# A change to a kernel

A Trainium2 kernel in raw Bass. Each change is traced through the code before it is run; then its result is given, and at the end why.

## The inputs

From the reference program:

~~~python
kernel_name = 'mk_adj_ffn_d1_adj_r2_e4d03a'
~~~

The reference program's inputs, by name, type and shape:

~~~text
x: float32 [16, 512, 256]
adj: float32 [16, 512, 512]
L0_gnn_W1: float32 [512, 256]
L0_gnn_b1: float32 [512]
L0_gnn_gamma: float32 [512]
L0_gnn_beta: float32 [512]
L0_gnn_W2: float32 [256, 512]
L0_gnn_b2: float32 [256]
L0_ffn_weight: float32 [256, 256]
~~~

## The kernel

This version passes the check below. Parts that the changes do not touch are left out, as marked.

~~~python
import concourse.bass as bass
from concourse import mybir
from concourse.alu_op_type import AluOpType as ALU
from contextlib import ExitStack
def adjacency_gnn_then_fp8_ffn(nc, x, adj, W1, b1, gamma, beta, W2, b2, ffn_w, out):
    FP32, FP16, BF16, U32 = mybir.dt.float32, mybir.dt.float16, mybir.dt.bfloat16, mybir.dt.uint32
    ACT = mybir.ActivationFunctionType
    AX = mybir.AxisListType
    PART = 128
    G, C, D = x.shape
    F = W1.shape[0]
    TILES, DT, FT = C // PART, D // PART, F // PART
    assert (TILES, DT, FT) == (4, 2, 4) and G >= 16 and W2.shape == (D, F) and ffn_w.shape == (D, D)
    PAIRS = TILES // 2
    SLOTS = 3
    ADDED = 9
    EPS = 1e-5
    FP8_MAX = 448.0
    AMAX_FLOOR = 1e-12
    SMALLEST = 1.2e-38
    M_SCALE = 64.0
    Z_DOWN = 1.0 / 16.0
    Z_SCALE = M_SCALE * Z_DOWN
    W_SCALE = 256.0
    X_SCALE = W_SCALE / F ** 0.5
    EXPONENT = 0x7F800000
    WEIGHT_FLOOR = 1e-30
    ROUND_FLOOR = 1.5 * 2.0 ** -6
    ROUND_SCALE = float(2 ** 20 - 1)
    ROUND_UP = float(2 ** 20)
    ROW_BOUND = 2.0 ** 17
    BIAS_BOUND = 2.0 ** -12
    BOUND_FLOOR = 1e-15
    W_PAD = 4
    U_STRIDE = D + 2
    x_dram = x.rearrange("g (p k) d -> g p k d", k=TILES)
    adj_dram = adj.rearrange("g (p k) e -> g p k e", k=TILES)
    out_dram = out.rearrange("g (p k) d -> g p k d", k=TILES)
    edge_w_dram = adj[:, 0, :]
    with ExitStack() as ctx:
        def sb(name, shape, dt):
            return ctx.enter_context(nc.sbuf_tensor(name, shape, dt))
        def sem(name):
            return ctx.enter_context(nc.semaphore(name))
        rows = sb("rows", [PART, 280], FP32)
        taken = [0]
        def small(*shape):
            size = 1
            for s in shape:
                size *= s
            at, taken[0] = taken[0], taken[0] + size
            part = rows[:, at:at + size]
            return part if len(shape) == 1 else part.rearrange("p (a b) -> p a b", b=shape[1])
        x1 = sb("x1", [PART, G, TILES, D], FP32)
        v = sb("v", [PART, G, TILES, D], FP32)
        w1_hi = sb("w1_hi", [PART, DT, F], FP16)
        w1_lo = sb("w1_lo", [PART, DT, F], FP16)
# ... lines 58 to 63 left out
        ident = sb("ident", [PART, PART], FP32)
        edge_w = sb("edge_w", [PART, TILES, G, W_PAD], BF16)
        H = [sb(f"H{s}", [PART, TILES, C], FP16) for s in range(SLOTS)]
        HT = [sb(f"HT{s}", [PART, TILES, TILES, PART], FP16) for s in range(SLOTS)]
        u = sb("u", [PART, TILES, D], FP32)
        u_hi = sb("u_hi", [PART, TILES, U_STRIDE], FP16)
# ... lines 70 to 75 left out
        r_parts = sb("r_parts", [PART, 2, TILES, F], FP16)
        r_hi, r_lo = r_parts[:, 0, :, :], r_parts[:, 1, :, :]
        rT_hi = sb("rT_hi", [PART, TILES, FT, PART], FP16)
        rT_lo = sb("rT_lo", [PART, TILES, FT, PART], FP16)
        adj_in = v[:, G - 2:G, :, :].rearrange("p g k d -> p (g k d)").rearrange("p (k e) -> p k e", k=TILES)
        squares = [part[:, k, :].bitcast(BF16) for part in (z_hi, z_lo) for k in range(DT)]
        xw = [rT_hi[:, 2 * q:2 * q + 2, :, :].rearrange("p t k c -> p (t k c)").bitcast(FP32) for q in range(PAIRS)]
        xw_hi, xw_lo = ([rT_lo[:, 2 * q + part, :, :].rearrange("p k c -> p (k c)") for q in range(PAIRS)] for part in range(2))
        minus_half, minus_one = small(TILES), small(TILES)
        eps_col, eps_f = small(TILES), small(TILES)
        act_gate, dve_gate = small(TILES), small(8)
        x_six, x_mv, x_var, x_rstd = small(TILES, 6), small(TILES, 2), small(TILES), small(TILES)
        count64, binv64, binv = small(TILES), small(TILES), [small(TILES) for p in range(2)]
        deg_safe, deg_inv = small(TILES), small(TILES)
        dinv_first, dinv1, dinv2 = small(TILES), small(TILES), [small(TILES) for p in range(2)]
        row_bound, h_scale, scale_sq, eps_row = small(TILES), small(TILES), small(TILES), small(TILES)
        h_sum, h_neg_mean, h_sq, h_var, h_rstd = small(TILES), small(TILES), small(TILES), small(TILES), small(TILES)
        v_six, v_mv = small(TILES, 6), small(TILES, 2)
        v_var, v_rstd, v_neg_mean, v_shift = small(TILES), small(TILES), small(TILES), small(TILES)
        v_amax, extremes = small(G), small(2, TILES)
        w_amax, w_amax_all, w_safe, w_pow2, w_inv, w_mul = small(4), small(4), small(4), small(4), small(4), small(4)
        dinv_mul, bias_mul, bias_col, bias_floor = small(2), small(1), small(DT), small(2)
        w2_sum, w2_neg_mean = small(DT), small(DT)
        ffn_scale = small(12)
        early_v = v[:, G - 8:G - 2, :, :].rearrange("p g k d -> p (g k d)")
# ... lines 101 to 115 left out
        psum = ctx.enter_context(nc.psum_tensor("banks", [PART, 8, 512], FP32))
        bank = [psum[:, i, :] for i in range(8)]
        def roles(n):
            p, d, z, w = [0, 1, 2, 3], 4, [5, 6], 7
            for _ in range(n):
                p, d, z, w = [z[1], w, p[0], d], p[1], [p[2], p[3]], z[0]
            return p, d, z, w
        def p_bank(n, j):
            return bank[roles(n)[0][j]]
        def d_bank(n):
            return bank[roles(n)[1]]
        def z_bank(n, k):
            return bank[roles(n)[2][k]]
        def xw_bank(n, q):
            p, d, z, w = roles(n)
            return bank[(w, p[0])[q]]
        def a_bank(n, t):
            p, d, z, w = roles(n)
            return bank[(p[1], p[2], p[3], z[0])[t]]
        def p2_bank(n, j):
            p, d, z, w = roles(n)
            return bank[(z[1], w, p[0] if n < G else z[0], d)[j]]
        def o_bank(n, t):
            p, d, z, w = roles(n)
            return bank[(p[1], p[2], p[3], z[0] if n < G else p[0])[t]]
# ... lines 141 to 155 left out
        ident_zero, ident_done, consts_done = sem("ident_zero"), sem("ident_done"), sem("consts_done")
        edge_rows_zero, edge_rows_T, edge_copied, edge_rest_done, edge_w_done, setup_vec = (
            sem("edge_rows_zero"), sem("edge_rows_T"), sem("edge_copied"), sem("edge_rest_done"), sem("edge_w_done"), sem("setup_vec"))
        w1_T, w1_hi_done, w1_done = sem("w1_T"), sem("w1_hi_done"), sem("w1_done")
        w2g_done, w2b_done, w2_sum_done, w2_mean_done, w2c_done, bias_col_done = (
            sem("w2g_done"), sem("w2b_done"), sem("w2_sum_done"), sem("w2_mean_done"), sem("w2c_done"), sem("bias_col_done"))
        amax_rows, amax_T, w2_amax_rows, w2_amax_T, scales_done, bias_floor_done = (
            sem("amax_rows"), sem("amax_T"), sem("w2_amax_rows"), sem("w2_amax_T"), sem("scales_done"), sem("bias_floor_done"))
        ffn_amax_row, base_second = sem("ffn_amax_row"), sem("base_second")
        w2_T, w2T_copied, w2_hi_done, w2_done, beta_w2_done = (
            sem("w2_T"), sem("w2T_copied"), sem("w2_hi_done"), sem("w2_done"), sem("beta_w2_done"))
        x_six_done, x_moments, x_var_done, x_rstd_done = sem("x_six_done"), sem("x_moments"), sem("x_var_done"), sem("x_rstd_done")
        u_done, u_hi_done, u_lo_done, base_half, base_done = (
            sem("u_done"), sem("u_hi_done"), sem("u_lo_done"), sem("base_half"), sem("base_done"))
        H_done = sem("H_done")
        p_psum, count_done, binv64_done, binv_done, m_hi_done, m_lo_done = (
            sem("p_psum"), sem("count_done"), sem("binv64_done"), sem("binv_done"), sem("m_hi_done"), sem("m_lo_done"))
        d_psum, deg_steps, dinv1_done, dinv2_done = sem("d_psum"), sem("deg_steps"), sem("dinv1_done"), sem("dinv2_done")
        row_bound_done, h_scale_done, scale_sq_done, eps_row_done = (
            sem("row_bound_done"), sem("h_scale_done"), sem("scale_sq_done"), sem("eps_row_done"))
        z_psum, z_hi_done, z_lo_done = sem("z_psum"), sem("z_hi_done"), sem("z_lo_done")
        xw_psum, xw_done, xw_hi_done, xw_lo_done = sem("xw_psum"), sem("xw_done"), sem("xw_hi_done"), sem("xw_lo_done")
        a_psum, a_done, relu_done, r_hi_done, r_lo_done = (
            sem("a_psum"), sem("a_done"), sem("relu_done"), sem("r_hi_done"), sem("r_lo_done"))
        mean_done, sq_done, h_var_done, h_rstd_done = sem("mean_done"), sem("sq_done"), sem("h_var_done"), sem("h_rstd_done")
# ... lines 181 to 192 left out
        def wait(eng, semaphore, count):
            if count > 0:
                eng.wait_ge(semaphore, count)
        def live(g):
            return 0 <= g < G
        def u_of(g):
            return v[:, g, :, :] if g < 2 else u[:, :, :]
        @block.sync
        def _(sp):
            def fetch_x(g):
                wait(sp, x_in[g % 4], 16 * (g // 4))
                sp.dma_start(x1[:, g, :, :], x_dram[g]).then_inc(x_in[g % 4], 16)
            def fetch_adj(g):
                wait(sp, H_done, g)
                sp.dma_start(adj_in, adj_dram[g]).then_inc(adj_fetched, 16)
            def transpose_mask(g):
                sp.wait_ge(H_done, g + 1)
                wait(sp, o_psum, TILES * (g - 2))
                sp.dma_start_transpose(HT[g % SLOTS][:, :, :, :].rearrange("p a b c -> p (a b) c"),
                                       H[g % SLOTS][:, :, :].rearrange("p a b -> p (a b)")).then_inc(HT_in[g % SLOTS], 16)
            def transpose_r_hi(g, t):
                sp.wait_ge(r_hi_done, TILES * g + t + 1)
                if t % 2 == 0:
                    wait(sp, xw_lo_done, PAIRS * (g - 1) + t // 2 + 1)
                sp.dma_start_transpose(rT_hi[:, t, :, :], r_hi[:, t, :]).then_inc(rT_hi_in[t], 16)
            def transpose_r_lo(g, t):
                sp.wait_ge(r_lo_done, TILES * g + t + 1)
                if t == 0:
                    wait(sp, p2_psum, TILES * g)
                sp.dma_start_transpose(rT_lo[:, t, :, :], r_lo[:, t, :]).then_inc(rT_lo_in[t], 16)
            def store_x1(g):
                sp.wait_ge(x1_done, TILES * (g + 1))
                sp.dma_start(out_dram[g], x1[:, g, :, :]).then_inc(x1_stored, 16)
            fetch_x(0)
            fetch_adj(0)
# ... lines 228 to 238 left out
            def transpose_r(g, t):
                transpose_r_hi(g, t)
                transpose_r_lo(g, t)
# ... lines 242 to 264 left out
            for g in range(ADDED, G):
                sp.wait_ge(out_done, g - ADDED + 1)
                sp.dma_start(out_dram[g], x1[:, g, :, :]).then_inc(out_stored, 16)
            sp.wait_ge(x1_stored, 16 * ADDED)
            sp.wait_ge(out_stored, 16 * (G - ADDED))
        @block.gpsimd
        def _(pool):
            nc.gpsimd.memset(ident[:, :], 0.0).then_inc(ident_zero, 1)
            pool.wait_ge(ident_zero, 1)
            nc.gpsimd.affine_select(out=ident[:, :], in_=ident[:, :], compare_op=ALU.not_equal, fill=1.0, base=0,
                                    pattern=[[-1, PART]], channel_multiplier=1).then_inc(ident_done, 1)
            nc.gpsimd.memset(minus_half[:, :], -0.5).then_inc(consts_done, 1)
            nc.gpsimd.memset(minus_one[:, :], -1.0).then_inc(consts_done, 1)
            nc.gpsimd.memset(eps_col[:, :], EPS).then_inc(consts_done, 1)
            nc.gpsimd.memset(eps_f[:, :], EPS * F).then_inc(consts_done, 1)
            nc.gpsimd.memset(u_hi[:, :, D:U_STRIDE], 1.0).then_inc(consts_done, 1)
            pool.wait_ge(consts_done, 5)
            def x_inverse_std(g):
                pool.wait_ge(x_moments, g + 1)
                nc.gpsimd.tensor_tensor(x_var[:, :], x_mv[:, :, 1], eps_col[:, :], ALU.add).then_inc(x_var_done, 1)
                pool.wait_ge(x_var_done, g + 1)
                nc.gpsimd.tensor_tensor(x_rstd[:, :], x_var[:, :], minus_half[:, :], ALU.pow).then_inc(x_rstd_done, 1)
            def u_low(g):
                pool.wait_ge(u_hi_done, g + 1)
                wait(pool, p_psum, TILES * g)
                nc.gpsimd.tensor_tensor(u_lo[:, :, :], u_of(g), u_hi[:, :, 0:D], ALU.subtract).then_inc(u_lo_done, 1)
            def base_first_half(g):
                if g == 0:
                    pool.wait_ge(b2_in, 16)
                nc.gpsimd.tensor_tensor(u_of(g), u_of(g), b2_all[:, :].unsqueeze(1).to_broadcast([PART, TILES, D]), ALU.add).then_inc(base_half, 1)
            def base_second_half(g):
                pool.wait_ge(base_half, max(g, 1))
                nc.gpsimd.tensor_tensor(x1[:, g, :, :], x1[:, g, :, :], u_of(g), ALU.add).then_inc(base_done, 1)
            def make_base(g):
                base_first_half(g)
                base_second_half(g)
            def row_scale(g):
                pool.wait_ge(dinv1_done, g + 1)
                if g == 0:
                    pool.wait_ge(bias_floor_done, 1)
                nc.gpsimd.tensor_scalar(row_bound[:, :], dinv1[:, :], ROW_BOUND, bias_floor[:, 1:2], ALU.mult, ALU.max).then_inc(row_bound_done, 1)
                pool.wait_ge(row_bound_done, g + 1)
                nc.gpsimd.tensor_tensor(h_scale[:, :], row_bound[:, :], minus_one[:, :], ALU.pow).then_inc(h_scale_done, 1)
# ... lines 308 to 310 left out
            def row_eps(g):
                nc.gpsimd.tensor_tensor(eps_row[:, :], scale_sq[:, :], eps_f[:, :], ALU.mult).then_inc(eps_row_done, 1)
            def h_inverse_std(g):
                pool.wait_ge(sq_done, TILES * (g + 1))
                pool.wait_ge(eps_row_done, g + 1)
                nc.gpsimd.tensor_tensor(h_var[:, :], h_sq[:, :], eps_row[:, :], ALU.add).then_inc(h_var_done, 1)
                pool.wait_ge(h_var_done, g + 1)
                nc.gpsimd.tensor_tensor(h_rstd[:, :], h_var[:, :], minus_half[:, :], ALU.pow).then_inc(h_rstd_done, 1)
            def v_inverse_std(g):
                pool.wait_ge(v_moments, g + 1)
                nc.gpsimd.tensor_tensor(v_var[:, :], v_mv[:, :, 1], eps_col[:, :], ALU.add).then_inc(v_var_done, 1)
                nc.gpsimd.tensor_scalar(v_neg_mean[:, :], v_mv[:, :, 0], -1.0, 0.0, ALU.mult, ALU.add).then_inc(v_var_done, 1)
                pool.wait_ge(v_var_done, 2 * (g + 1))
                nc.gpsimd.tensor_tensor(v_rstd[:, :], v_var[:, :], minus_half[:, :], ALU.pow).then_inc(v_rstd_done, 1)
                pool.wait_ge(v_rstd_done, g + 1)
                nc.gpsimd.tensor_tensor(v_shift[:, :], v_neg_mean[:, :], v_rstd[:, :], ALU.mult).then_inc(v_shift_done, 1)
            def xw_low(g, q):
                pool.wait_ge(xw_hi_done, PAIRS * g + q + 1)
                nc.gpsimd.tensor_tensor(xw_lo[q], xw[q], xw_hi[q], ALU.subtract).then_inc(xw_lo_done, 1)
            def r_low(g, t):
                pool.wait_ge(r_hi_done, TILES * g + t + 1)
                nc.gpsimd.tensor_tensor(r_lo[:, t, :], h[:, t, :], r_hi[:, t, :], ALU.subtract).then_inc(r_lo_done, 1)
            def edge_weight_parts():
                pool.wait_ge(edge_w_done, 1)
                nc.gpsimd.tensor_tensor(edge_rest, edge_cols, edge_w[:, :, :, 0], ALU.subtract).then_inc(edge_rest_done, 1)
                pool.wait_ge(edge_rest_done, 1)
                nc.gpsimd.tensor_copy(edge_w[:, :, :, 1], edge_rest).then_inc(edge_w_done, 1)
                pool.wait_ge(edge_w_done, 2)
                nc.gpsimd.tensor_tensor(edge_rest2, edge_rest, edge_w[:, :, :, 1], ALU.subtract).then_inc(edge_rest_done, 1)
                pool.wait_ge(edge_rest_done, 2)
                nc.gpsimd.tensor_copy(edge_w[:, :, :, 2], edge_rest2).then_inc(edge_w_done, 1)
            x_inverse_std(0)
            edge_weight_parts()
            u_low(0)
            pool.wait_ge(w2_in, 16)
            pool.wait_ge(gamma_in, 16)
            nc.gpsimd.tensor_tensor(w2g, w2_raw, gamma_row.unsqueeze(1).to_broadcast([PART, DT, F]), ALU.mult).then_inc(w2g_done, 1)
            pool.wait_ge(beta_in, 16)
            nc.gpsimd.tensor_tensor(w2b, w2_raw, beta_row.unsqueeze(1).to_broadcast([PART, DT, F]), ALU.mult).then_inc(w2b_done, 1)
            def step(n):
                if 1 < n < G:
                    make_base(n)
                if n == 0:
                    x_inverse_std(1)
                if live(n):
                    row_scale(n)
# ... lines 357 to 384 left out
            for n in range(G + 1):
# ... lines 386 to 392 left out
                if 0 <= n - 3 < ADDED:
                    pool.wait_ge(y_done, n - 2)
                    nc.gpsimd.dma_start(out_dram[n - 3], x1[:, n - 3, :, :], accum_op=ALU.add).then_inc(out_added, 16)
            pool.wait_ge(out_added, 16 * ADDED)
        @block.scalar
        def _(act):
# ... lines 399 to 401 left out
            nc.scalar.activation(act_gate[:, 0:1], ident[:, 0:1], ACT.Copy)
            def u_high(g):
                act.wait_ge(u_done, TILES * (g + 1))
                wait(act, p_psum, TILES * g)
                nc.scalar.activation(u_hi[:, :, 0:D], u_of(g), ACT.Copy).then_inc(u_hi_done, 1)
            def m_high(n, j):
                act.wait_ge(binv64_done, TILES * n + j + 1)
                nc.scalar.activation(m_hi[:, j, :], p_bank(n, j)[:, 0:D], ACT.Copy, scale=binv64[:, j:j + 1]).then_inc(m_hi_done, 1)
            def square(g, t):
                act.wait_ge(mean_done, g + 1)
                nc.scalar.activation(squares_first[t] if g == 0 else squares[t], h[:, t, :], ACT.Square, bias=h_neg_mean[:, t:t + 1],
                                     accum_out=h_sq[:, t:t + 1]).then_inc(sq_done, 1)
            def z_high(n, k):
                act.wait_ge(z_psum, DT * n + k + 1)
                nc.scalar.activation(z_hi[:, k, :], z_bank(n, k)[:, :], ACT.Copy, scale=Z_DOWN).then_inc(z_hi_done, 1)
            def normalise_v(g, t):
                act.wait_ge(v_shift_done, g + 1)
                nc.scalar.activation(v[:, g, t, :], x1[:, g, t, :], ACT.Identity,
                                     bias=v_shift[:, t:t + 1], scale=v_rstd[:, t:t + 1]).then_inc(v_done, 1)
            def xw_high(g, q):
                act.wait_ge(xw_done, TILES * g + 2 * q + 2)
                nc.scalar.activation(xw_hi[q], xw[q], ACT.Copy).then_inc(xw_hi_done, 1)
            def relu(n, t):
                act.wait_ge(h_scale_done, n + 1)
                act.wait_ge(a_done, TILES * n + t + 1)
                nc.scalar.activation(h[:, t, :], h[:, t, :], ACT.Relu, scale=h_scale[:, t:t + 1],
                                     accum_out=h_sum[:, t:t + 1]).then_inc(relu_done, 1)
            def r_high(n, t):
                act.wait_ge(relu_done, TILES * n + t + 1)
                nc.scalar.activation(r_hi[:, t, :], h[:, t, :], ACT.Copy).then_inc(r_hi_done, 1)
            def m2_high(n, j):
                act.wait_ge(p2_psum, TILES * (n - 1) + j + 1)
                nc.scalar.activation(m_hi[:, j, :], p2_bank(n, j)[:, 0:D], ACT.Copy, scale=binv[(n - 1) % 2][:, j:j + 1]).then_inc(m2_hi_done, 1)
            def negative_mean(n):
                act.wait_ge(relu_done, TILES * (n + 1))
                nc.scalar.activation(h_neg_mean[:, :], h_sum[:, :], ACT.Copy, scale=-1.0 / F).then_inc(mean_done, 1)
            def edge_weights():
                act.wait_ge(edge_rows_T, 1)
                edge_psum = edge_bank.rearrange("p (k c) -> p k c", k=TILES)[:, :, 0:G]
                nc.scalar.activation(edge_cols, edge_psum, ACT.Copy).then_inc(edge_copied, 1)
                act.wait_ge(edge_copied, 1)
                act.wait_ge(edge_rows_zero, 2)
                nc.scalar.activation(edge_w[:, :, :, 0], edge_cols, ACT.Copy).then_inc(edge_w_done, 1)
            def split_w1(k):
                act.wait_ge(scales_done, 1)
                act.wait_ge(w1_T, k + 1)
                nc.scalar.activation(w1_hi[:, k, :], w1T_banks[k], ACT.Copy, scale=w_mul[:, 0:1]).then_inc(w1_hi_done, 1)
            def sum_w2(o):
                act.wait_ge(w2g_done, 1)
                nc.scalar.activation(w2g[:, o, :], w2g[:, o, :], ACT.Copy, accum_out=w2_sum[:, o:o + 1]).then_inc(w2_sum_done, 1)
            def centre_w2():
                act.wait_ge(w2_sum_done, DT)
                nc.scalar.activation(w2_neg_mean[:, :], w2_sum[:, :], ACT.Copy, scale=-1.0 / F).then_inc(w2_mean_done, 1)
                act.wait_ge(w2_mean_done, 1)
                for o in range(DT):
                    nc.scalar.activation(w2g[:, o, :], w2g[:, o, :], ACT.Identity, bias=w2_neg_mean[:, o:o + 1]).then_inc(w2c_done, 1)
            def bias_through_w2(o):
                act.wait_ge(w2b_done, 1)
                nc.scalar.activation(w2b[:, o, :], w2b[:, o, :], ACT.Copy, accum_out=bias_col[:, o:o + 1]).then_inc(bias_col_done, 1)
            def evict_w2():
                for q in range(PAIRS):
                    act.wait_ge(w2_T, q + 1)
                    nc.scalar.activation(w2T_raw[:, 2 * q:2 * q + 2, :].rearrange("p k d -> p (k d)"), w2T_banks[q], ACT.Copy).then_inc(w2T_copied, 1)
            def split_w2():
                act.wait_ge(w2T_copied, PAIRS)
                act.wait_ge(scales_done, 2)
                nc.scalar.activation(w2_hi[:, :, :], w2T_raw, ACT.Copy, scale=w_mul[:, 1:2]).then_inc(w2_hi_done, 1)
            edge_weights()
            u_high(0)
            split_w1(0)
            def first_step():
                for j in range(TILES):
                    m_high(0, j)
                split_w1(1)
                z_high(0, 0)
                z_high(0, 1)
                sum_w2(0)
                sum_w2(1)
                centre_w2()
                bias_through_w2(0)
                u_high(1)
                relu(0, 0)
                r_high(0, 0)
                bias_through_w2(1)
                relu(0, 1)
                r_high(0, 1)
                evict_w2()
# ... lines 489 to 569 left out
            def ffn_abs(n):
                act.wait_ge(vT_psum, n + 1)
                wait(act, q_rounder_done, n - 1)
                nc.scalar.activation(q_abs[n % 2], vT_banks[n % 2].rearrange("p k c -> p (k c)"), ACT.Abs,
                                     scale=ffn_scale[:, 8:9]).then_inc(q_abs_done, 1)
            def ffn_out(n):
                if n == 0:
                    act.wait_ge(x1_stored, 16 * ADDED)
                act.wait_ge(y_psum, n + 1)
                nc.scalar.activation(x1[:, n, :, :].rearrange("p k d -> p (k d)"), y_banks[n].rearrange("p b c -> p (b c)"), ACT.Copy,
                                     scale=ffn_scale[:, 7:8]).then_inc(y_done, 1)
# ... lines 581 to 586 left out
        def _(dve):
            chain = [0]
            def link(ins):
                chain[0] += 1
                ins.then_inc(setup_vec, 1)
                dve.wait_ge(setup_vec, chain[0])
            nc.vector.memset(edge_rows, 0.0).then_inc(edge_rows_zero, 1)
            nc.vector.memset(edge_w[:, :, :, :], 0.0).then_inc(edge_rows_zero, 1)
            def make_base_of_1():
                nc.vector.tensor_tensor(u_of(1), u_of(1), b2_all[:, :].unsqueeze(1).to_broadcast([PART, TILES, D]), ALU.add).then_inc(base_second, 1)
                dve.wait_ge(base_second, 1)
                nc.vector.tensor_tensor(x1[:, 1, :, :], x1[:, 1, :, :], u_of(1), ALU.add).then_inc(base_second, 1)
            def x_stats(g, t):
                if t == 0:
                    dve.wait_ge(x_in[g % 4], 16 * (g // 4 + 1))
                    nc.vector.memset(dve_gate[:, 0:1], 0.0)
                nc.vector.bn_stats(x_six[:, t, :], x1[:, g, t, :]).then_inc(x_six_done, 1)
            def x_aggregate(g):
                dve.wait_ge(x_six_done, TILES * (g + 1))
                nc.vector.memset(dve_gate[:, 1:2], 0.0)
                for t in range(TILES):
                    ins = nc.vector.bn_aggr(x_mv[:, t, :], x_six[:, t, :])
                ins.then_inc(x_moments, 1)
            def x_statistics(g):
                for t in range(TILES):
                    x_stats(g, t)
                x_aggregate(g)
            def make_u(g):
                dve.wait_ge(x_rstd_done, g + 1)
                if g > 2:
                    dve.wait_ge(base_done, g - 1)
                for t in range(TILES):
                    nc.vector.tensor_scalar(u_of(g)[:, t, :], x1[:, g, t, :], x_mv[:, t, 0:1], x_rstd[:, t:t + 1],
                                            ALU.subtract, ALU.mult).then_inc(u_done, 1)
            def make_mask(g):
                dve.wait_ge(adj_fetched, 16 * (g + 1))
                wait(dve, p2_psum, TILES * (g - 2))
                nc.vector.tensor_scalar(H[g % SLOTS][:, :, :], adj_in, 0.0, None, ALU.not_equal).then_inc(H_done, 1)
            def invert_count(n, j):
                dve.wait_ge(p_psum, TILES * n + j + 1)
                nc.vector.tensor_scalar(count64[:, j:j + 1], p_bank(n, j)[:, D:D + 1], 1.0, 1.0 / M_SCALE, ALU.max, ALU.mult).then_inc(count_done, 1)
                dve.wait_ge(count_done, TILES * n + j + 1)
                nc.vector.reciprocal(binv64[:, j:j + 1], count64[:, j:j + 1]).then_inc(binv64_done, 1)
            def m_low(n, j):
                dve.wait_ge(m_hi_done, TILES * n + j + 1)
                nc.vector.scalar_tensor_tensor(m_lo[:, j, :], p_bank(n, j)[:, 0:D], binv64[:, j:j + 1], m_hi[:, j, :],
                                               ALU.mult, ALU.subtract).then_inc(m_lo_done, 1)
            def keep_binv(n):
                dve.wait_ge(binv64_done, TILES * (n + 1))
                nc.vector.tensor_scalar(binv[n % 2][:, :], binv64[:, :], 1.0 / M_SCALE, None, ALU.mult).then_inc(binv_done, 1)
            def degrees(n):
                sums, deg, dinv = (d_bank(n)[:, a:b] for a, b in ((0, 16), (16, 20), (20, 24)))
                dve.wait_ge(d_psum, n + 1)
                if n == 2:
                    link(nc.vector.tensor_reduce(w_amax_all[:, 3:4], ffn_amax_early_bank, AX.X, ALU.max))
                nc.vector.tensor_reduce(deg, sums.rearrange("p (k c) -> p k c", c=W_PAD), AX.X, ALU.add).then_inc(deg_steps, 1)
                dve.wait_ge(deg_steps, 4 * n + 1)
                nc.vector.tensor_scalar(deg_safe[:, :], deg, SMALLEST, None, ALU.max).then_inc(deg_steps, 1)
                dve.wait_ge(deg_steps, 4 * n + 2)
                nc.vector.reciprocal(deg_inv[:, :], deg_safe[:, :]).then_inc(deg_steps, 1)
                dve.wait_ge(deg_steps, 4 * n + 3)
                now = dinv_first[:, :] if n == 0 else dinv
                nc.vector.scalar_tensor_tensor(now, deg, 0.0, deg_inv[:, :], ALU.is_gt, ALU.mult).then_inc(deg_steps, 1)
                dve.wait_ge(deg_steps, 4 * n + 4)
                if n > 0:
                    nc.vector.tensor_scalar(dinv2[n % 2][:, :], now, dinv_mul[:, 1:2], None, ALU.mult).then_inc(dinv2_done, 1)
                nc.vector.tensor_scalar(dinv1[:, :], now, dinv_mul[:, 0:1], None, ALU.mult).then_inc(dinv1_done, 1)
            def v_stats(g, t):
                if g == G - 1:
                    dve.wait_ge(x1_done, TILES * g + t + 1)
                    nc.vector.memset(dve_gate[:, 2:3], 0.0)
                elif t == 0:
                    dve.wait_ge(x1_done, TILES * (g + 1))
                    nc.vector.memset(dve_gate[:, 2:3], 0.0)
                nc.vector.bn_stats(v_six[:, t, :], x1[:, g, t, :]).then_inc(v_six_done, 1)
            def v_aggregate(g):
                dve.wait_ge(v_six_done, TILES * (g + 1))
                nc.vector.memset(dve_gate[:, 3:4], 0.0)
                for t in range(TILES):
                    ins = nc.vector.bn_aggr(v_mv[:, t, :], v_six[:, t, :])
                ins.then_inc(v_moments, 1)
            def z_low(n, k):
                dve.wait_ge(z_hi_done, DT * n + k + 1)
                nc.vector.scalar_tensor_tensor(z_lo[:, k, :], z_bank(n, k)[:, :], Z_DOWN, z_hi[:, k, :],
                                               ALU.mult, ALU.subtract).then_inc(z_lo_done, 1)
            def scale_xw(n, q):
                if n == 1 and q == 0:
                    dve.wait_ge(beta_w2_done, 1)
                dve.wait_ge(xw_psum, PAIRS * (n - 1) + q + 1)
                dve.wait_ge(h_rstd_done, n)
                for tt in range(2):
                    t = 2 * q + tt
                    nc.vector.scalar_tensor_tensor(xw[q][:, D * tt:D * (tt + 1)], xw_bank(n, q)[:, D * tt:D * (tt + 1)], h_rstd[:, t:t + 1],
                                                   beta_w2[:, :], ALU.mult, ALU.add).then_inc(xw_done, 1)
            def make_h(n, t):
                dve.wait_ge(dinv1_done, n + 1)
                dve.wait_ge(a_psum, TILES * n + t + 1)
                nc.vector.scalar_tensor_tensor(h[:, t, :], a_bank(n, t)[:, :], dinv1[:, t:t + 1], b1_all[:, :],
                                               ALU.mult, ALU.add).then_inc(a_done, 1)
            def m2_low(n, j):
                dve.wait_ge(m2_hi_done, TILES * (n - 1) + j + 1)
                nc.vector.scalar_tensor_tensor(m_lo[:, j, :], p2_bank(n, j)[:, 0:D], binv[(n - 1) % 2][:, j:j + 1], m_hi[:, j, :],
                                               ALU.mult, ALU.subtract).then_inc(m2_lo_done, 1)
            def largest_v(g):
                dve.wait_ge(v_done, TILES * (g + 1))
                nc.vector.tensor_reduce(v_amax[:, g:g + 1], v[:, g, :, :], AX.XY, ALU.max,
                                        apply_absolute_value=True).then_inc(v_amax_done, 1)
            def largest_v_from_x1(g):
                nc.vector.tensor_reduce(extremes[:, 0, :], x1[:, g, :, :], AX.X, ALU.max).then_inc(extremes_done, 1)
                nc.vector.tensor_reduce(extremes[:, 1, :], x1[:, g, :, :], AX.X, ALU.min).then_inc(extremes_done, 1)
                dve.wait_ge(extremes_done, 2)
                dve.wait_ge(v_shift_done, g + 1)
                link(nc.vector.tensor_tensor(extremes, extremes, v_rstd.unsqueeze(1).to_broadcast([PART, 2, TILES]), ALU.mult))
                link(nc.vector.tensor_tensor(extremes, extremes, v_shift.unsqueeze(1).to_broadcast([PART, 2, TILES]), ALU.add))
                nc.vector.tensor_reduce(v_amax[:, g:g + 1], extremes, AX.XY, ALU.max, apply_absolute_value=True).then_inc(v_amax_done, 1)
            def xw_low_last(g, q):
                dve.wait_ge(xw_hi_done, PAIRS * g + q + 1)
                nc.vector.tensor_tensor(xw_lo[q], xw[q], xw_hi[q], ALU.subtract).then_inc(xw_lo_done, 1)
            def add_o(n, t):
                if n == 2:
                    dve.wait_ge(base_second, 2)
                else:
                    dve.wait_ge(base_done, max(n - 1, 1))
                dve.wait_ge(dinv2_done, n)
                dve.wait_ge(o_psum, TILES * (n - 1) + t + 1)
                nc.vector.scalar_tensor_tensor(x1[:, n - 1, t, :], o_bank(n, t)[:, 0:D], dinv2[(n - 1) % 2][:, t:t + 1], x1[:, n - 1, t, :],
                                               ALU.mult, ALU.add).then_inc(x1_done, 1)
            def w1_magnitude():
                dve.wait_ge(w1_in, 16)
                nc.vector.tensor_reduce(w_amax[:, 0:1], w1_raw, AX.XY, ALU.max, apply_absolute_value=True).then_inc(amax_rows, 1)
            def b1_magnitude():
                dve.wait_ge(b1_in, 16)
                link(nc.vector.tensor_reduce(bias_floor[:, 0:1], b1_all[:, :], AX.X, ALU.max, apply_absolute_value=True))
                nc.vector.tensor_scalar(bias_floor[:, 1:2], bias_floor[:, 0:1], BIAS_BOUND, BOUND_FLOOR, ALU.mult, ALU.max).then_inc(bias_floor_done, 1)
            def scale_w1():
                dve.wait_ge(amax_T, 1)
                link(nc.vector.tensor_reduce(w_amax_all[:, 0:1], amax_bank[:, 0:PART], AX.X, ALU.max))
                link(nc.vector.tensor_scalar(w_safe[:, 0:1], w_amax_all[:, 0:1], WEIGHT_FLOOR, None, ALU.max))
                link(nc.vector.tensor_scalar(w_pow2[:, 0:1].bitcast(U32), w_safe[:, 0:1].bitcast(U32), EXPONENT, None, ALU.bitwise_and))
                link(nc.vector.reciprocal(w_inv[:, 0:1], w_pow2[:, 0:1]))
                nc.vector.tensor_scalar(w_mul[:, 0:1], w_inv[:, 0:1], W_SCALE, None, ALU.mult).then_inc(scales_done, 1)
                link(nc.vector.tensor_scalar(dinv_mul[:, 0:1], w_pow2[:, 0:1], 1.0 / (Z_SCALE * W_SCALE), None, ALU.mult))
            def finish_w1(k):
                dve.wait_ge(w1_hi_done, k + 1)
                nc.vector.scalar_tensor_tensor(w1_lo[:, k, :], w1T_banks[k], w_mul[:, 0:1], w1_hi[:, k, :],
                                               ALU.mult, ALU.subtract).then_inc(w1_done, 1)
            def w2_magnitude():
                dve.wait_ge(w2c_done, DT)
                link(nc.vector.tensor_reduce(w_amax[:, 2:3], w2g, AX.XY, ALU.max, apply_absolute_value=True))
            def ffn_magnitude():
                dve.wait_ge(ffn_in, 16)
                nc.vector.tensor_reduce(w_amax[:, 3:4], ffn_raw, AX.X, ALU.max, apply_absolute_value=True).then_inc(ffn_amax_row, 1)
            def w2_and_bias_magnitude():
                dve.wait_ge(bias_col_done, DT)
                link(nc.vector.tensor_reduce(w_amax[:, 1:2], bias_col[:, :], AX.X, ALU.max, apply_absolute_value=True))
                nc.vector.scalar_tensor_tensor(w_amax[:, 1:2], w_amax[:, 1:2], 1.0 / F, w_amax[:, 2:3], ALU.mult, ALU.max).then_inc(w2_amax_rows, 1)
            def scale_w2():
                dve.wait_ge(w2_amax_T, 1)
                link(nc.vector.tensor_reduce(w_amax_all[:, 1:2], w2_amax_bank, AX.X, ALU.max))
                link(nc.vector.tensor_scalar(w_safe[:, 1:2], w_amax_all[:, 1:2], WEIGHT_FLOOR, None, ALU.max))
                link(nc.vector.tensor_scalar(w_pow2[:, 1:2].bitcast(U32), w_safe[:, 1:2].bitcast(U32), EXPONENT, None, ALU.bitwise_and))
                link(nc.vector.reciprocal(w_inv[:, 1:2], w_pow2[:, 1:2]))
                nc.vector.tensor_scalar(w_mul[:, 1:2], w_inv[:, 1:2], W_SCALE, None, ALU.mult).then_inc(scales_done, 1)
            def apply_scale_of_w2():
                link(nc.vector.tensor_scalar(bias_mul[:, :], w_inv[:, 1:2], X_SCALE, None, ALU.mult))
                link(nc.vector.tensor_scalar(dinv_mul[:, 1:2], w_pow2[:, 1:2], 1.0 / X_SCALE, None, ALU.mult))
                nc.vector.tensor_scalar(dinv2[0][:, :], dinv_first[:, :], dinv_mul[:, 1:2], None, ALU.mult).then_inc(dinv2_done, 1)
                nc.vector.tensor_scalar(beta_w2[:, :], bias_bank, bias_mul[:, :], None, ALU.mult).then_inc(beta_w2_done, 1)
            def finish_w2():
                dve.wait_ge(w2_hi_done, 1)
                nc.vector.scalar_tensor_tensor(w2_lo[:, :, :], w2T_raw, w_mul[:, 1:2], w2_hi[:, :, :],
                                               ALU.mult, ALU.subtract).then_inc(w2_done, 1)
# ... lines 759 to 763 left out
                    link(nc.vector.reciprocal(ffn_scale[:, 6:7], w_mul[:, 3:4]))
                if part == 1:
                    link(nc.vector.tensor_scalar(wq_in, ffn_raw, w_mul[:, 3:4], None, ALU.mult))
                if part == 2:
                    link(nc.vector.scalar_tensor_tensor(wq_rounder, wq_in, -1.0, wq_in, ALU.mult, ALU.max))
                if part == 3:
                    link(nc.vector.tensor_scalar(wq_rounder, wq_rounder, ROUND_FLOOR, ROUND_SCALE, ALU.max, ALU.mult))
                if part == 4:
                    link(nc.vector.tensor_tensor(wq_sum, wq_in, wq_rounder, ALU.add))
                if part == 5:
                    link(nc.vector.tensor_tensor(wq[:, :, :].rearrange("p k d -> p (k d)"), wq_sum, wq_rounder, ALU.subtract))
            x_statistics(0)
            make_u(0)
            make_mask(0)
            w1_magnitude()
            b1_magnitude()
            scale_w1()
            x_stats(1, 0)
            def first_step():
                invert_count(0, 0)
                invert_count(0, 1)
                m_low(0, 0)
                invert_count(0, 2)
                m_low(0, 1)
                invert_count(0, 3)
                m_low(0, 2)
                m_low(0, 3)
                finish_w1(0)
                x_stats(1, 1)
                x_stats(1, 2)
                z_low(0, 0)
                x_stats(1, 3)
                x_aggregate(1)
                finish_w1(1)
                z_low(0, 1)
                degrees(0)
                keep_binv(0)
                make_u(1)
                make_h(0, 0)
                make_mask(1)
                make_h(0, 1)
                w2_magnitude()
                make_h(0, 2)
                w2_and_bias_magnitude()
                make_h(0, 3)
# ... lines 809 to 888 left out
            nc.vector.tensor_scalar(ffn_scale[:, 8:9], ffn_scale[:, 3:4], FP8_MAX, ROUND_UP, ALU.mult, ALU.mult).then_inc(ffn_scales_done, 1)
            nc.vector.tensor_scalar(ffn_scale[:, 4:5], ffn_scale[:, 3:4], FP8_MAX, None, ALU.mult).then_inc(ffn_scales_done, 1)
            dve.wait_ge(ffn_scales_done, 2)
            link(nc.vector.reciprocal(ffn_scale[:, 5:6], ffn_scale[:, 4:5]))
            link(nc.vector.tensor_tensor(ffn_scale[:, 7:8], ffn_scale[:, 5:6], ffn_scale[:, 6:7], ALU.mult))
            def ffn_rounder(n):
                dve.wait_ge(q_abs_done, n + 1)
                wait(dve, q_low_done, n - 1)
                wait(dve, q_high_done, n - 1)
                nc.vector.tensor_scalar(q_rounder[n % 2], q_abs[n % 2], ROUND_FLOOR * ROUND_UP, None, ALU.max).then_inc(q_rounder_done, 1)
            def ffn_sum(n):
                dve.wait_ge(q_rounder_done, n + 1)
                nc.vector.scalar_tensor_tensor(q_sum[n % 2], vT_banks[n % 2].rearrange("p k c -> p (k c)"), ffn_scale[:, 4:5],
                                               q_rounder[n % 2], ALU.mult, ALU.add).then_inc(q_sum_done, 1)
            def ffn_subtract(n):
                dve.wait_ge(q_sum_done, n + 1)
                wait(dve, y_psum, n - 1)
                nc.vector.tensor_tensor(qT[n % 2][:, 1, :], q_sum[n % 2][:, C:2 * C], q_rounder[n % 2][:, C:2 * C], ALU.subtract).then_inc(q_last_done if n == G - 1 else q_high_done, 1)
            def ffn_plain_out(n):
                dve.wait_ge(y_psum, n + 1)
                row = x1[:, n, :, :].rearrange("p k d -> p (k d)")
                nc.vector.scalar_tensor_tensor(row, y_banks[n].rearrange("p b c -> p (b c)"), ffn_scale[:, 7:8], row,
                                               ALU.mult, ALU.add).then_inc(out_done, 1)
            ffn_rounder(0)
            for n in range(G):
                ffn_sum(n)
                if n < ADDED + 2 or n == G - 1:
                    ffn_subtract(n)
                if live(n + 1):
                    ffn_rounder(n + 1)
                if n >= ADDED + 2:
                    ffn_plain_out(n - 2)
            ffn_plain_out(G - 2)
            ffn_plain_out(G - 1)
        @block.tensor
        def _(pe):
            def on_all_partitions(dst, column):
                return nc.tensor.transpose(dst, column.to_broadcast([PART, PART]), ident[:, :])
            def edge_sums(n, j, parts, last=True):
                mask, dst = H[n % SLOTS], p_bank(n, j)
                for k in range(TILES):
                    for part in parts:
                        low = part == "lo"
                        cols = D if low else D + 1
                        moving = u_lo[:, k, :] if low else u_hi[:, k, 0:D + 1]
                        ins = nc.tensor.matmul(dst[:, 0:cols], mask[:, k, PART * j:PART * (j + 1)], moving,
                                               start=(k == 0 and not low), stop=(k == TILES - 1 and low))
                if last:
                    ins.then_inc(p_psum, 1)
            def transpose_w1():
                pe.wait_ge(w1_in, 16)
                for k in range(DT):
                    for f in range(FT):
                        ins = nc.tensor.transpose(w1T_banks[k][:, PART * f:PART * (f + 1)], w1_raw[:, f, PART * k:PART * (k + 1)], ident[:, :])
                    ins.then_inc(w1_T, 1)
            def first_maxima():
                pe.wait_ge(amax_rows, 1)
                pe.wait_ge(edge_copied, 1)
                on_all_partitions(amax_bank[:, 0:PART], w_amax[:, 0:1]).then_inc(amax_T, 1)
            def first_edge_sums():
                transpose_w1()
                pe.wait_ge(consts_done, 5)
                pe.wait_ge(H_done, 1)
                pe.wait_ge(u_hi_done, 1)
                for j in range(TILES):
                    edge_sums(0, j, ("hi",), last=False)
                    if j == 0:
                        first_maxima()
                pe.wait_ge(u_lo_done, 1)
                for j in range(TILES):
                    edge_sums(0, j, ("lo",))
            def degree_sums(n):
                pe.wait_ge(HT_in[n % SLOTS], 16 * (n // SLOTS + 1))
                if n == 0:
                    pe.wait_ge(edge_w_done, 3)
                    pe.wait_ge(w1_done, 1)
                wait(pe, x1_done, TILES * (n - 2) + 1)
                if n == 2:
                    pe.wait_ge(ffn_amax_row, 1)
                    on_all_partitions(ffn_amax_early_bank, w_amax[:, 3:4])
# ... lines 969 to 1002 left out
            def through_w1(n, t):
                for k in range(DT):
                    hi, lo = z_hi[:, k, PART * t:PART * (t + 1)], z_lo[:, k, PART * t:PART * (t + 1)]
                    nc.tensor.matmul(a_bank(n, t)[:, :], hi, w1_hi[:, k, :], start=(k == 0), stop=False)
                    nc.tensor.matmul(a_bank(n, t)[:, :], hi, w1_lo[:, k, :], start=False, stop=False)
                    ins = nc.tensor.matmul(a_bank(n, t)[:, :], lo, w1_hi[:, k, :], start=False, stop=(k == DT - 1))
                ins.then_inc(a_psum, 1)
# ... lines 1010 to 1053 left out
            def transpose_w2():
                pe.wait_ge(w2c_done, DT)
                pe.wait_ge(dinv1_done, 1)
                for q in range(PAIRS):
                    for kk in range(2):
                        for o in range(DT):
                            f = 2 * q + kk
                            ins = nc.tensor.transpose(w2T_banks[q][:, D * kk + PART * o:D * kk + PART * (o + 1)],
                                                      w2g[:, o, PART * f:PART * (f + 1)], ident[:, :])
                    ins.then_inc(w2_T, 1)
            def spread_w2_maxima():
                pe.wait_ge(a_done, TILES)
                pe.wait_ge(w2_amax_rows, 1)
                on_all_partitions(w2_amax_bank, w_amax[:, 1:2])
                for o in range(DT):
                    ins = nc.tensor.matmul(bias_bank[:, PART * o:PART * (o + 1)], bias_col[:, o:o + 1].to_broadcast([PART, PART]),
                                           ident[:, :], start=True, stop=True)
                ins.then_inc(w2_amax_T, 1)
            pe.wait_ge(ident_done, 1)
            pe.wait_ge(edge_in, 16)
            for k in range(TILES):
                ins = nc.tensor.transpose(edge_bank[:, PART * k:PART * (k + 1)], edge_rows[:, PART * k:PART * (k + 1)], ident[:, :])
            ins.then_inc(edge_rows_T, 1)
            def step(n):
                if n == 0:
                    first_edge_sums()
                elif live(n):
                    pe.wait_ge(H_done, n + 1)
                    pe.wait_ge(u_lo_done, n + 1)
                    for j in range(TILES):
                        if n == 1 and j >= 2:
                            pe.wait_ge(w2T_copied, j - 1)
# ... lines 1086 to 1109 left out
                elif live(n - 1):
                    pe.wait_ge(dinv1_done, n + 1)
                    for j in range(TILES):
                        edge_sums2(n, j)
# ... lines 1114 to 1149 left out
_INS = ["x", "adj", "L0_gnn_W1", "L0_gnn_b1", "L0_gnn_gamma", "L0_gnn_beta", "L0_gnn_W2", "L0_gnn_b2", "L0_ffn_weight"]
def kernel(**inputs):
# ... lines 1152 to 1157 left out
    for name in _INS:
        a = _np.ascontiguousarray(inputs[name])
        arrays[f"in_{name}_dram"] = a
        args.append(nc.dram_tensor(f"in_{name}_dram", a.shape, _mybir.dt.from_np(a.dtype), kind="ExternalInput").ap())
    shape = arrays["in_x_dram"].shape
    args.append(nc.dram_tensor("out_0_dram", shape, _mybir.dt.float32, kind="ExternalOutput").ap())
# ... lines 1164 to 1167 left out
~~~

## The check

Each version is built for the chip and then run in the instruction-level simulator with its race detector on. The run must end, and the outputs must be finite and agree with the reference within bounds. A version can fail by a data race, a semaphore race, a deadlock, NaN or inf, wrong values, a read of memory that it has not written, or a refusal by the build. The simulator fills memory that was never written with NaN and refuses most reads of bytes that still belong to an earlier tile. The race detector takes semaphore waits and drains, with what follows from them, as order. Queue order serves between TensorE's matmuls and transposes, except in the row-tile case below; on another engine it does not order a compute instruction's write after an earlier compute instruction's read, whatever the distance. It also counts as data races, when nothing orders them, two engines on one PSUM bank and 32-partition quadrant, reads included; two matmuls from different row tiles of one tiling mode into one bank and quadrant; and two Pool instructions in which different Q7 cores both read or both write the same 16 partitions, the cores being counted from each operand's start partition. A wait on an engine's compute instruction covers its earlier compute instructions. Most reads of SBUF or PSUM bytes last written under another tensor's name are refused, padding included.

## Change 1, to the kernel above

~~~diff
--- before.py
+++ after.py
@@ -42,7 +42,7 @@
             return ctx.enter_context(nc.sbuf_tensor(name, shape, dt))
         def sem(name):
             return ctx.enter_context(nc.semaphore(name))
-        rows = sb("rows", [PART, 280], FP32)
+        rows = sb("rows", [PART, 288], FP32)
         taken = [0]
         def small(*shape):
             size = 1
@@ -85,6 +85,7 @@
         eps_col, eps_f = small(TILES), small(TILES)
         act_gate, dve_gate = small(TILES), small(8)
         x_six, x_mv, x_var, x_rstd = small(TILES, 6), small(TILES, 2), small(TILES), small(TILES)
+        x_neg_mean, x_shift = small(TILES), small(TILES)
         count64, binv64, binv = small(TILES), small(TILES), [small(TILES) for p in range(2)]
         deg_safe, deg_inv = small(TILES), small(TILES)
         dinv_first, dinv1, dinv2 = small(TILES), small(TILES), [small(TILES) for p in range(2)]
@@ -165,6 +166,7 @@
         w2_T, w2T_copied, w2_hi_done, w2_done, beta_w2_done = (
             sem("w2_T"), sem("w2T_copied"), sem("w2_hi_done"), sem("w2_done"), sem("beta_w2_done"))
         x_six_done, x_moments, x_var_done, x_rstd_done = sem("x_six_done"), sem("x_moments"), sem("x_var_done"), sem("x_rstd_done")
+        first_neg_mean_done, first_shift_done = sem("first_neg_mean_done"), sem("first_shift_done")
         u_done, u_hi_done, u_lo_done, base_half, base_done = (
             sem("u_done"), sem("u_hi_done"), sem("u_lo_done"), sem("base_half"), sem("base_done"))
         H_done = sem("H_done")
@@ -284,8 +286,14 @@
                 nc.gpsimd.tensor_tensor(x_var[:, :], x_mv[:, :, 1], eps_col[:, :], ALU.add).then_inc(x_var_done, 1)
                 pool.wait_ge(x_var_done, g + 1)
                 nc.gpsimd.tensor_tensor(x_rstd[:, :], x_var[:, :], minus_half[:, :], ALU.pow).then_inc(x_rstd_done, 1)
+            def first_x_shift():
+                nc.gpsimd.tensor_scalar(x_neg_mean[:, :], x_mv[:, :, 0], -1.0, 0.0, ALU.mult, ALU.add).then_inc(first_neg_mean_done, 1)
+                pool.wait_ge(first_neg_mean_done, 1)
+                pool.wait_ge(x_rstd_done, 1)
+                nc.gpsimd.tensor_tensor(x_shift[:, :], x_neg_mean[:, :], x_rstd[:, :], ALU.mult).then_inc(first_shift_done, 1)
             def u_low(g):
-                pool.wait_ge(u_hi_done, g + 1)
+                pool.wait_ge(u_done, TILES * (g + 1))
+                pool.wait_ge(u_hi_done, TILES + g)
                 wait(pool, p_psum, TILES * g)
                 nc.gpsimd.tensor_tensor(u_lo[:, :, :], u_of(g), u_hi[:, :, 0:D], ALU.subtract).then_inc(u_lo_done, 1)
             def base_first_half(g):
@@ -340,8 +348,9 @@
                 pool.wait_ge(edge_rest_done, 2)
                 nc.gpsimd.tensor_copy(edge_w[:, :, :, 2], edge_rest2).then_inc(edge_w_done, 1)
             x_inverse_std(0)
+            first_x_shift()
+            u_low(0)
             edge_weight_parts()
-            u_low(0)
             pool.wait_ge(w2_in, 16)
             pool.wait_ge(gamma_in, 16)
             nc.gpsimd.tensor_tensor(w2g, w2_raw, gamma_row.unsqueeze(1).to_broadcast([PART, DT, F]), ALU.mult).then_inc(w2g_done, 1)
@@ -466,8 +475,10 @@
                 act.wait_ge(w2T_copied, PAIRS)
                 act.wait_ge(scales_done, 2)
                 nc.scalar.activation(w2_hi[:, :, :], w2T_raw, ACT.Copy, scale=w_mul[:, 1:2]).then_inc(w2_hi_done, 1)
+            act.wait_ge(first_shift_done, 1)
+            for t in range(TILES):
+                nc.scalar.activation(u_hi[:, t, 0:D], x1[:, 0, t, :], ACT.Identity, bias=x_shift[:, t:t + 1], scale=x_rstd[:, t:t + 1]).then_inc(u_hi_done, 1)
             edge_weights()
-            u_high(0)
             split_w1(0)
             def first_step():
                 for j in range(TILES):
@@ -645,12 +656,13 @@
                 dve.wait_ge(deg_steps, 4 * n + 2)
                 nc.vector.reciprocal(deg_inv[:, :], deg_safe[:, :]).then_inc(deg_steps, 1)
                 dve.wait_ge(deg_steps, 4 * n + 3)
-                now = dinv_first[:, :] if n == 0 else dinv
-                nc.vector.scalar_tensor_tensor(now, deg, 0.0, deg_inv[:, :], ALU.is_gt, ALU.mult).then_inc(deg_steps, 1)
+                nc.vector.scalar_tensor_tensor(dinv, deg, 0.0, deg_inv[:, :], ALU.is_gt, ALU.mult).then_inc(deg_steps, 1)
                 dve.wait_ge(deg_steps, 4 * n + 4)
-                if n > 0:
-                    nc.vector.tensor_scalar(dinv2[n % 2][:, :], now, dinv_mul[:, 1:2], None, ALU.mult).then_inc(dinv2_done, 1)
-                nc.vector.tensor_scalar(dinv1[:, :], now, dinv_mul[:, 0:1], None, ALU.mult).then_inc(dinv1_done, 1)
+                if n == 0:
+                    nc.vector.tensor_scalar(dinv_first[:, :], dinv, 1.0, None, ALU.mult)
+                else:
+                    nc.vector.tensor_scalar(dinv2[n % 2][:, :], dinv, dinv_mul[:, 1:2], None, ALU.mult).then_inc(dinv2_done, 1)
+                nc.vector.tensor_scalar(dinv1[:, :], dinv, dinv_mul[:, 0:1], None, ALU.mult).then_inc(dinv1_done, 1)
             def v_stats(g, t):
                 if g == G - 1:
                     dve.wait_ge(x1_done, TILES * g + t + 1)
@@ -773,12 +785,11 @@
                 if part == 5:
                     link(nc.vector.tensor_tensor(wq[:, :, :].rearrange("p k d -> p (k d)"), wq_sum, wq_rounder, ALU.subtract))
             x_statistics(0)
+            make_mask(0)
             make_u(0)
-            make_mask(0)
             w1_magnitude()
             b1_magnitude()
             scale_w1()
-            x_stats(1, 0)
             def first_step():
                 invert_count(0, 0)
                 invert_count(0, 1)
@@ -789,6 +800,7 @@
                 m_low(0, 2)
                 m_low(0, 3)
                 finish_w1(0)
+                x_stats(1, 0)
                 x_stats(1, 1)
                 x_stats(1, 2)
                 z_low(0, 0)
@@ -924,7 +936,7 @@
         def _(pe):
             def on_all_partitions(dst, column):
                 return nc.tensor.transpose(dst, column.to_broadcast([PART, PART]), ident[:, :])
-            def edge_sums(n, j, parts, last=True):
+            def edge_sums(n, j, parts):
                 mask, dst = H[n % SLOTS], p_bank(n, j)
                 for k in range(TILES):
                     for part in parts:
@@ -933,8 +945,7 @@
                         moving = u_lo[:, k, :] if low else u_hi[:, k, 0:D + 1]
                         ins = nc.tensor.matmul(dst[:, 0:cols], mask[:, k, PART * j:PART * (j + 1)], moving,
                                                start=(k == 0 and not low), stop=(k == TILES - 1 and low))
-                if last:
-                    ins.then_inc(p_psum, 1)
+                ins.then_inc(p_psum, 1)
             def transpose_w1():
                 pe.wait_ge(w1_in, 16)
                 for k in range(DT):
@@ -946,14 +957,15 @@
                 pe.wait_ge(edge_copied, 1)
                 on_all_partitions(amax_bank[:, 0:PART], w_amax[:, 0:1]).then_inc(amax_T, 1)
             def first_edge_sums():
-                transpose_w1()
                 pe.wait_ge(consts_done, 5)
                 pe.wait_ge(H_done, 1)
-                pe.wait_ge(u_hi_done, 1)
-                for j in range(TILES):
-                    edge_sums(0, j, ("hi",), last=False)
-                    if j == 0:
-                        first_maxima()
+                for k in range(TILES):
+                    pe.wait_ge(u_hi_done, k + 1)
+                    for j in range(TILES):
+                        nc.tensor.matmul(p_bank(0, j)[:, 0:D + 1], H[0][:, k, PART * j:PART * (j + 1)], u_hi[:, k, 0:D + 1],
+                                         start=(k == 0), stop=False)
+                transpose_w1()
+                first_maxima()
                 pe.wait_ge(u_lo_done, 1)
                 for j in range(TILES):
                     edge_sums(0, j, ("lo",))
@@ -1070,6 +1082,8 @@
                                            ident[:, :], start=True, stop=True)
                 ins.then_inc(w2_amax_T, 1)
             pe.wait_ge(ident_done, 1)
+            for _ in range(26):
+                nc.tensor.transpose(bank[5][:, 0:PART], ident[:, :], ident[:, :])
             pe.wait_ge(edge_in, 16)
             for k in range(TILES):
                 ins = nc.tensor.transpose(edge_bank[:, PART * k:PART * (k + 1)], edge_rows[:, PART * k:PART * (k + 1)], ident[:, :])
~~~

### Trace

1. The hunks, in order.
- `rows` grows from 280 to 288 FP32 columns.
- `x_neg_mean` and `x_shift` are added, four columns each.
- Semaphores `first_neg_mean_done` and `first_shift_done` are added.
- Pool gains `first_x_shift`. `u_low` now waits `u_done >= 4(g+1)` and `u_hi_done >= 4+g`.
- Pool start: `u_low(0)` now precedes `edge_weight_parts()`.
- ACT start: four Identity activations write `u_hi` from `x1[:, 0]` before `edge_weights()`; `u_high(0)` goes.
- `degrees`: at n=0 the inverse goes to PSUM `dinv`, then to `dinv_first`.
- DVE start: `make_mask(0)` precedes `make_u(0)`; `x_stats(1, 0)` moves behind `finish_w1(0)`.
- PE: `last` is dropped; the hi sums run k outside, j inside, before `transpose_w1` and `first_maxima`.
- PE: 26 warm-up transposes go to `bank[5]`.

2. Do the columns fit? With G=16, up to `dve_gate` 28; x group 40 → 68; new 8 → 76; counts 16 → 92; degree 8 → 100; dinv 16 → 116; row group 16 → 132; h 20 → 152; v_six and v_mv 32 → 184; v 16 → 200; `v_amax` 16 and `extremes` 8 → 224; w 24 → 248; dinv_mul to bias_floor 7 → 255; w2 4 → 259; `ffn_scale` 12 → 271. That is under 288, and the SBUF growth is 32 bytes.

3. `first_x_shift` reads `x_mv[:, :, 0]` after the `x_moments >= 1` wait in `x_inverse_std(0)`. The `x_shift` product waits `first_neg_mean_done` and `x_rstd_done`, so both operands have landed. The two ops have the same form as `v_neg_mean` and `v_shift`, all on partitions 0 to 127 of SBUF. Can `x_aggregate(1)` overwrite `x_mv` during the Pool read? DVE first waits `p_psum >= 1` in `invert_count(0, 0)`; PE raises that after `u_lo_done >= 1`; Pool issues `u_low(0)` after waiting on `first_neg_mean_done`. Ordered through that chain.

4. New ACT writes: `u_hi[:, t, 0:D]` from `x1[:, 0, t, :]`, bias `x_shift`, scale `x_rstd`. `first_shift_done` carries the Pool's waits, and the Pool's `x_moments` wait carries DVE's wait on `x_in[0]`, so the x DMA is covered. The operands are FP32 `[P,1]` columns, output FP16 in SBUF, which is the shape `normalise_v` uses apart from dtype. The Trainium skill's ScalarE page gives ACTIVATE as `func(scale * in + bias)` with per-partition pointer operands, so this is x·rstd − mean·rstd. DVE computes (x − mean)·rstd; `u_lo` is DVE's `u` minus the actual `u_hi`, so a different rounding is absorbed in the low part.

5. Who overwrites those inputs? `x_inverse_std(1)` rewrites `x_rstd` after `x_moments >= 2`. DVE reaches that after `p_psum`, which needs `u_hi_done >= 4` at PE. `base_second_half(0)` writes `x1[:, 0]`; on Pool it can only follow `u_low(0)`, whose waits `u_hi_done >= 4` and `u_done >= 4` cover both the ACT and DVE reads. The printed step calls bases only for n > 1, so the call for 0 is in left-out lines, but the printed Pool start issues no base before `u_low(0)`.

6. Counts on `u_hi_done`: 4 after g=0, 5 after g=1, 4+g in general. `u_low(1)` waits 5, a middle g=8 waits 12, and g=15 waits 19. All equal the total. Dropping the transitive `u_done` from ACT is made up by the explicit `u_done` wait. `u_high(1)` overwrites `u_hi` only after `p_psum >= 4`, thus after `u_low(0)` and the hi matmuls.

7. Hi matmuls: k=0 waits `u_hi_done >= 1`, k=3 waits 4. Each reads only tile k plus column D, memset under `consts_done >= 5`. `H[0]` is under `H_done >= 1`. Banks are 0 to 3, one group each, start only at k=0. The PSUM page of the Trainium skill says a first matmul clears its own bank's bits only, so four open groups do not disturb each other. The lo pass uses start False, stop at k=3, and raises `p_psum` once per j, 4 in all.

8. Previously `u_hi_done` also covered the ACT copy out of `edge_bank`; now ACT copies it after `u_hi`. Would hi sums hit `edge_bank` unguarded? The bank lines are left out. Printed evidence: `first_maxima` waits `edge_copied` before writing `amax_bank`, which points to a shared bank. In the passing code `amax_bank` was written amid the sums with DVE reading it while later sums ran, so it does not lie in banks 0 to 3. Nothing printed puts `edge_bank` there. Left as a small residue.

9. `transpose_w1` now follows the hi sums. `w1T_banks[0]` is tied to bank 4 by `degree_sums`' wait on `w1_done`; `w1T_banks[1]` is still read by `finish_w1(1)` after z banks 5 and 6 are in use. So neither is a z bank, and a sum bank would have been spoiled in the earlier order too. `w1_T` still reaches `split_w1`.

10. Deadlock? PE: edge transposes, hi sums need H and `u_hi`. ACT: `u_hi` needs Pool's shift, which needs DVE's x statistics. DVE: mask needs `adj_fetched`, then `make_u(0)`. PE then waits `amax_rows` (DVE, after `make_u`) and `edge_copied` (ACT, after `edge_rows_T`). Pool `u_low(0)` needs only `u_done` and `u_hi_done`. DVE `scale_w1` needs `amax_T`. Pool's edge parts need ACT's `edge_w_done`. There is no cycle.

11. `edge_weight_parts` now runs after `u_low(0)`. `degree_sums(0)` still waits `edge_w_done >= 3`, so `edge_w` is safe. `p_psum` no longer implies that `edge_rest` is finished with. `make_h(0, 0)` is still behind `dinv1_done` and so behind the edge parts. The placement of `edge_rest` is left out and no printed line collides.

12. `degrees(0)`: the write of `dinv` to bank 4 columns 20 to 24 is FP32, with one PSUM input. Two reads follow the wait `deg_steps >= 4`. `dinv_first` has no increment; its reader `apply_scale_of_w2` runs after DVE's own `dinv1_done >= 1` wait in `make_h(0, 0)`, which covers the earlier instruction.

13. Does PE reach bank 4 while DVE still reads `dinv`? `roles(1)` gives p = [6, 7, 0, 4]. `edge_sums(1, 3)` waits `w2T_copied >= 2`, and `transpose_w2` waits `dinv1_done >= 1`, raised by the last read of `dinv`. Step 0's a banks are 1, 2, 3, 5, so `through_w1` leaves bank 4 alone there.

14. `x_stats(1, 0)` overwrites `x_six[:, 0]` read by `bn_aggr` of g=0. DVE's `setup_vec` and `count_done` waits stand between. `make_mask(0)` reads `v[:, G-2:G]` while `make_u(0)` writes `v[:, 0]`; these are disjoint.

15. Warm-ups: `ident_done` is waited; FP32 identity into `bank[5][:, 0:128]`. No other engine touches PSUM before the next PE increments, and PE to PE is queue order. Nothing reads those values as results: later users of bank 5 write it afresh.

16. Weighing: no fault follows from the printed lines. The riskiest new access is DVE's late reading of `dinv` in bank 4, closed by `pe.wait_ge(dinv1_done, 1)` in `transpose_w2`. What remains is hidden placement of `edge_bank` and `edge_rest`. The forecast is a pass.

Verdict before the run: it passes the check (chance of passing: 86 in 100).

### Result

The version passed the check. It also gave the right result on a Trainium2 chip.

## Why change 1 passed

A near version failed with a data race:

~~~text
PsumBankConflict: PSUM bank conflict (core 0): PE WRITE(banks) and the earlier DVE READ(banks) both use PSUM bank 4, partitions 0-31, and nothing orders them: the earlier instruction is DVE instruction #58 and engine PE is only synchronized with DVE instructions through #57.
Prior Instruction I-2537 : DVE TensorScalarPtr out=[dt.float32@rows_set+100:[[288, 128], [1, 4]]] in=[dt.float32@banks_set+2068:[[4096, 128], [1, 4]], 1] op0=AluOpType.mult reverse0=False op1=AluOpType.bypass reverse1=False apply_transpose=False is_tensor_scalar_addr=False is_scalar_tensor_tensor=False is_tensor_tensor_scan=False negate_second_output=False  update:S[setup_vec]++1
[cut]
~~~

From that version to this one:

~~~diff
--- before.py
+++ after.py
@@ -659,9 +659,9 @@
                 nc.vector.scalar_tensor_tensor(dinv, deg, 0.0, deg_inv[:, :], ALU.is_gt, ALU.mult).then_inc(deg_steps, 1)
                 dve.wait_ge(deg_steps, 4 * n + 4)
-                if n > 0:
+                if n == 0:
+                    nc.vector.tensor_scalar(dinv_first[:, :], dinv, 1.0, None, ALU.mult)
+                else:
                     nc.vector.tensor_scalar(dinv2[n % 2][:, :], dinv, dinv_mul[:, 1:2], None, ALU.mult).then_inc(dinv2_done, 1)
                 nc.vector.tensor_scalar(dinv1[:, :], dinv, dinv_mul[:, 0:1], None, ALU.mult).then_inc(dinv1_done, 1)
-                if n == 0:
-                    link(nc.vector.tensor_scalar(dinv_first[:, :], dinv, 1.0, None, ALU.mult))
             def v_stats(g, t):
                 if g == G - 1:
~~~

The tightest place is DVE's extra read of `dinv` in PSUM bank 4 at n = 0. PE may reuse that bank once `pe.wait_ge(dinv1_done, 1)` in `transpose_w2` passes, and `edge_sums(1, 3)`, whose `roles(1)` bank is 4, sits behind `w2T_copied`.

Here `dinv_first` is copied before the instruction that carries `.then_inc(dinv1_done, 1)`. The check's rule that a wait on an engine's compute instruction covers its earlier compute instructions then brings both reads under that wait.

In the near version the copy came after it, as `link(nc.vector.tensor_scalar(dinv_first[:, :], dinv, 1.0, None, ALU.mult))`. Its increment goes to `setup_vec`, on which only DVE is printed waiting.

The message fits. Instruction #58 reads `banks_set+2068`, which is 4·512 + 20, the first `dinv` column. It writes `rows_set+100`, which is `dinv_first`, and PE is ordered only through #57, the `dinv1` write. The message does not name the PE write. A transpose of `transpose_w2` is likely: `edge_sums(1, 3)` waits `w2T_copied >= 2` before it writes bank 4, which points to `w2T_banks[1]` being that bank. A matmul of `edge_sums(1, 3)` does not fit, because PE's wait on `H_done >= 2` before it covers DVE's `make_mask(1)` and with it #58.

The deciding rule is the bank and quadrant rule, stated by the check and the message. The Trainium skill's PSUM page agrees that two engines on one bank and quadrant at once collide. The near version on a chip: not run.

The trace in hindsight. The forecast was right. Steps 12 and 13 decided it: both `dinv` reads stand before the `dinv1_done` increment, and PE's way to bank 4 runs through `transpose_w2`.

Recounted: 271 columns used of 288 with G = 16; `u_hi_done` 4, 5, 12 and 19 for g = 0, 1, 8 and 15; `roles(1)` gives p = [6, 7, 0, 4].

Steps 8, 9 and 11 rested on left-out placements of `edge_bank`, `w1T_banks` and `edge_rest`, and step 5 partly on unprinted base calls. The pass settles those doubts for the simulator, and the chip run gave the right result.

To carry over. When a change adds a read of a PSUM bank near the semaphore increment that releases the bank to another engine, check that the read is issued before the incrementing instruction. An increment on a semaphore which that other engine never waits on does not protect it, unless a later increment or a chain of waits and increments leads from it to a wait of that engine before its access.
